# A change to a kernel

A Trainium2 kernel in raw Bass. Each change is traced through the code before it is run; then its result is given, and at the end why.

## The inputs

The reference program's inputs, by name, type and shape:

~~~text
x: float32 [4, 512, 512]
ctx_1024: float32 [4, 512, 256]
g_xattn: float32 [2]
g_ffn: float32 [2]
L0_xattn_in_proj_w: float32 [512, 256]
L0_xattn_conv_w: float32 [512, 1, 4]
L0_xattn_conv_b: float32 [512]
L0_xattn_x_proj_w: float32 [48, 512]
L0_xattn_dt_proj_w: float32 [512, 16]
L0_xattn_dt_proj_b: float32 [512]
L0_xattn_A_log: float32 [512, 16]
L0_xattn_D: float32 [512]
L0_ffn_w1: float32 [2048, 512]
L0_ffn_w2: float32 [512, 2048]
L1_xattn_Wq: float32 [128, 256]
L1_xattn_bq: float32 [128]
L1_xattn_Wk: float32 [128, 256]
L1_xattn_bk: float32 [128]
L1_ffn_proj1: float32 [2048, 512]
L1_ffn_proj1_bias: float32 [2048]
L1_ffn_proj2: float32 [512, 2048]
L1_ffn_proj2_bias: float32 [512]
L1_ffn_gate_w: float32 [512, 8]
~~~

## The kernel

This version passes the check below. Parts that the changes do not touch are left out, as marked.

~~~python
from contextlib import ExitStack
import numpy as np
import concourse.bass as bass
from concourse import mybir
F32 = mybir.dt.float32
BF16 = mybir.dt.bfloat16
ALU = mybir.AluOpType
ACT = mybir.ActivationFunctionType
AX = mybir.AxisListType
P = 128
B = 4
L = 512
D = 512
C = 256
FF = 2048
NS = 16
R = 16
TAPS = 4
T = L // P
J = D // P
KC = C // P
FT = FF // P
FC = FF // 512
HALF = 2
W = HALF * L
HN = NS * (J // HALF)
SCANBUFS = 3
DECAYBUFS = 3
RING = 4
PAD = TAPS - 1
LN_EPS = 1e-5
Q_EPS = 1e-5
MAGIC = 1.5 * 2.0 ** 23
SLOTS = 15
PC_CONVW, PC_CONVB, PC_DTB, PC_D, PC_ALOG = 0, TAPS, TAPS + 1, TAPS + 2, TAPS + 3
PC_N = TAPS + 3 + NS
SCAN_SLOTS = {4: (0, None), 5: (1, 2), 6: (3, 4), 7: (5, 6), 8: (7, 8), 9: (9, 10), 10: (11, 12), 11: (13, 14), 12: (15, None)}
QK_SLOT = 5
ATT_SLOTS = {6: 0, 7: 1, 8: 2, 9: 3}
ATT_LAST_SLOT = 10
ZSTAT_SLOT = 10
ZS_SLOT = 12
GATE_SLOT = 13
QUANT_SLOT = 14
DT_BANKS = (0, 1, 5, 6)
FFN_UP = {5: (None, 0), **{6 + i: (2 * i + 1, 2 * i + 2) for i in range(FT // 2 - 1)}, 13: (FT - 1, None)}
FFN_DOWN = {6: (0, None), **{7 + i: (2 * i + 1, 2 * i + 2) for i in range(FT // 2 - 1)}, 14: (None, FT - 1)}
def state_at(slot, which):
    return SCAN_SLOTS[slot][which] if slot in SCAN_SLOTS else None
class Tally:
    def __init__(self, sem, per):
        self.sem, self.per, self.n = sem, per, 0
    def start(self):
        assert self.n in (0, self.per), (self.n, self.per)
        self.n = 0
    def link(self, eng, b, ins):
        self.n += 1
        ins.then_inc(self.sem, 1)
        eng.wait_ge(self.sem, b * self.per + self.n)
def program(nc, x_d, ctxT_d, ipw_d, xpw_d, dtw_d, pch_d, w1_d, w2_d, wqk_d, bqk_d, ffn_d, b1_d, b2_d, gate_d,
            ident_d, identb_d, pick_d, out_d):
    with ExitStack() as ctx:
        def sb(name, shape, dt=F32):
            return ctx.enter_context(nc.sbuf_tensor(name, shape, dt))
        def sem(name):
            return ctx.enter_context(nc.semaphore(name))
        banks = [ctx.enter_context(nc.psum_tensor(f"bank{i}", [P, 512], F32)) for i in range(8)]
        ident = sb("ident", [P, P])
        identb = sb("identb", [P, P], BF16)
        pick = sb("pick", [P, 2 * NS], BF16)
        ones = sb("ones", [P, P])
        expo = sb("expo", [P, 2])
        ipw = sb("ipw", [P, KC, D])
        xpw = sb("xpw", [P, J, P])
        dtw = sb("dtw", [R, D])
        pch = sb("pch", [P, J, PC_N])
        a_neg = sb("a_neg", [P, J, NS])
# ... lines 78 to 80 left out
        b2 = sb("b2", [P, D])
        gates = sb("gates", [P, 4])
        w1q = sb("w1q", [P, J, FF], BF16)
        w2q = sb("w2q", [P, FT, D], BF16)
        wsum = sb("wsum", [P, 2])
        wstat = sb("wstat", [P, 2, 4])
        ring = sb("ring", [P, RING, 2 * D])
        ctxT = sb("ctxT", [P, KC, L])
# ... lines 89 to 94 left out
        work = sb("work", [P, SCANBUFS, HALF, L])
# ... lines 96 to 108 left out
        stage = sb("stage", [P, 4 * FF])
# ... lines 110 to 117 left out
        zs = (xn, qk)
        fst = sb("fst", [P, T, 24])
        bf_bank = [banks[i][:, :].bitcast(BF16) for i in range(8)]
        s_const = sem("s_const")
        s_stage = sem("s_stage")
        s_ctx = sem("s_ctx")
        s_x = sem("s_x")
# ... lines 125 to 127 left out
        s_ones = sem("s_ones")
        s_aneg = sem("s_aneg")
        s_gates = sem("s_gates")
        s_b2 = sem("s_b2")
        s_wsq = sem("s_wsq")
        s_wmean = sem("s_wmean")
        s_wms = sem("s_wms")
        s_wstat = sem("s_wstat")
        s_wscaled = sem("s_wscaled")
        s_wq = sem("s_wq")
        s_pad = sem("s_pad")
        s_inproj = sem("s_inproj")
        s_inprojc = sem("s_inprojc")
# ... lines 141 to 160 left out
        s_scan = sem("s_scan")
        s_hc = sem("s_hc")
        s_acc = sem("s_acc")
        s_qkmm = sem("s_qkmm")
        s_qk = sem("s_qk")
        s_emm = sem("s_emm")
        s_emax = sem("s_emax")
# ... lines 168 to 174 left out
        s_y = sem("s_y")
# ... lines 176 to 209 left out
        pool_f = Tally(sem("pool_f"), 2 * T)
        dve_w = Tally(sem("dve_w"), 0)
        consts = (
            (ipw[:], ipw_d.rearrange("(k p) e -> p k e", p=P)),
            (pch[:], pch_d.rearrange("(j p) c -> p j c", p=P)),
            (xpw[:], xpw_d.rearrange("(k p) e -> p k e", p=P)),
            (gates[:], gate_d), (dtw[:], dtw_d), (pick[:], pick_d), (ident[:], ident_d), (identb[:], identb_d),
            (bqk[:], bqk_d), (b1[:], b1_d), (b2[:], b2_d),
            (wqk[:, :, 0, :], wqk_d[0].rearrange("(k p) e -> p k e", p=P)),
            (wqk[:, :, 1, :], wqk_d[1].rearrange("(k p) e -> p k e", p=P)),
        )
        const_wait = len(consts) * 16
        carried = {e: sem(f"s_carried_{e}") for e in ("dve", "pool")}
        def carry_wait(eng, name):
            eng.sem_inc(carried[name], 1)
        block = ctx.enter_context(nc.Block())
        @block.sync
        def _(sp):
            def load_ring(slot, f):
                sp.dma_start(ring[:, slot, :], ffn_d[f]).then_inc(s_ring[slot], 16)
            sp.dma_start(ctxT[:], ctxT_d[0].rearrange("(k p) l -> p k l", p=P)).then_inc(s_ctx, 16)
            for dst, src in consts:
                sp.dma_start(dst, src).then_inc(s_const, 16)
            sp.dma_start(xres[:], x_d[0].rearrange("(t p) d -> p t d", p=P)).then_inc(s_x, 16)
            sp.dma_start(stage[:].rearrange("p (k f) -> p k f", k=J),
# ... lines 235 to 240 left out
            def load_context(b):
                sp.wait_ge(s_qkmm, (b - 1) * 2 + 2)
                sp.dma_start(ctxT[:], ctxT_d[b].rearrange("(k p) l -> p k l", p=P)).then_inc(s_ctx, 16)
# ... lines 244 to 266 left out
        def _(pe):
# ... lines 268 to 275 left out
            def bcast_next(b, slot, which, i):
                n = state_at(slot, which)
                if n is not None and n + 1 < NS:
                    scan_bcast(b, n + 1, i)
            def att_transpose(b, j):
                pe.wait_ge(s_eprob, b * J + j + 1)
                for k in range(J):
                    last = pe.transpose(banks[1][:, k * P:(k + 1) * P], ex[:, k * P:(k + 1) * P], ident[:])
                last.then_inc(s_eT, 1)
# ... lines 285 to 332 left out
            def q_transposes(b, ts):
                for t in ts:
                    pe.wait_ge(s_q1, b * T + t + 1)
                    if t:
                        pe.wait_ge(s_qT, b * T + t)
                    else:
                        pe.wait_ge(s_x1, b * T + T - 1)
                    for k in range(J):
                        last = pe.transpose(bf_bank[1][:, k * P:(k + 1) * P], q1[:, t % 2, k * P:(k + 1) * P], identb[:])
                    last.then_inc(s_q1T, 1)
# ... lines 343 to 422 left out
                                     start=f == 0, stop=f == FT - 1)
                last.then_inc(s_fmm2, 1)
            def middle(b, m, prev, scans, rest):
                if rest:
                    up1(b, 3, range(FC - 1))
                    down1(b, 1)
                    up1(b, 3, (FC - 1,))
                    norm_transpose(b, 0)
                    transpose_h(b, 2)
                if scans:
                    low_rank(m)
                if rest:
                    down1(b, 2)
                    norm_transpose(b, 1)
                    transpose_h(b, 3)
                if scans:
                    step_sizes(m, prev)
                if rest:
                    attend(b, 0)
                    down1(b, 3)
                if scans:
                    scan_bcast(m, 0, 0)
                if rest:
                    norm_transpose(b, 2)
                    attend(b, 1)
                if scans:
                    scan_bcast(m, 0, 1)
                if rest:
                    norm_transpose(b, 3)
                    attend(b, 2)
            def pass_(b, scans, rest=True):
                m, prev = (b + 1, b) if rest else (0, None)
                for slot in range(SLOTS):
# ... lines 456 to 502 left out
                        if slot == 5:
                            norm_transpose(b, 7)
                        f_up(b, ups[1])
                    if scans:
                        bcast_next(m, slot, 1, 0)
                        if slot == GATE_SLOT:
                            gate_transposes(m, (2, 3))
# ... lines 510 to 514 left out
                            q_transposes(m, (0, 1))
                    if rest:
                        f_down(b, downs[1])
                    if scans and slot == QUANT_SLOT:
                        q_transposes(m, (2, 3))
            def weights(slot):
                if slot == 4:
                    weight_mean(0)
                if slot == 9:
                    weight_mean(1)
            def weight_mean(i):
                pe.wait_ge(s_wsq, i + 1)
                pe.matmul(banks[3][:, i:i + 1], ones[:], wsum[:, i:i + 1], start=True, stop=True).then_inc(s_wmean, 1)
            pe.wait_ge(s_const, const_wait)
            pe.wait_ge(s_ones, 2)
            pass_(None, True, rest=False)
            pe.wait_ge(s_wq, 8)
            with pe.Fori(0, B - 1) as i:
# ... lines 533 to 535 left out
        def _(act):
# ... lines 537 to 607 left out
                    act.wait_ge(s_dbuP, prev * NS + NS)
                copy_bc(b, 0, i)
            def middle(b, m, prev, scans, rest):
                if rest:
                    gelu1(b, 3)
                    norm_copy(b, 0)
                    h_copy(b, 2)
                if scans:
                    low_rank_copy(m, prev)
                if rest:
                    norm_copy(b, 1)
                    h_copy(b, 3)
                if scans:
                    softplus(m, prev)
                    first_copy(m, prev, 0)
                if rest:
                    norm_copy(b, 2)
                if scans:
                    first_copy(m, prev, 1)
                if rest:
                    norm_copy(b, 3)
# ... lines 629 to 685 left out
            def pass_(b, scans, rest=True):
                m, prev = (b + 1, b) if rest else (0, None)
                for slot in range(SLOTS):
# ... lines 689 to 718 left out
                    if rest:
                        if slot < 2:
                            h_copy(b, slot)
                    else:
                        weights(slot)
                    if scans:
                        if slot == 1:
# ... lines 726 to 745 left out
                        if slot == QUANT_SLOT:
                            q_copy(m, range(T))
            def weights(slot):
                if slot == 4:
                    square(0, w1q[:].rearrange("p a b -> p (a b)"))
                if 5 <= slot < 7:
                    quantise(0, 2 * (slot - 5))
                    quantise(0, 2 * (slot - 5) + 1)
                if slot == 9:
                    square(1, w2q[:].rearrange("p a b -> p (a b)"))
                if 10 <= slot < 14:
                    quantise(1, slot - 10)
            act.wait_ge(s_const, const_wait)
            act.activation(gates[:], gates[:], ACT.Tanh).then_inc(s_gates, 1)
            act.activation(a_neg[:], pch[:, :, PC_ALOG:], ACT.Exp).then_inc(s_aneg, 1)
            act.wait_ge(s_aneg, 1)
            act.activation(a_neg[:], a_neg[:], ACT.Copy, scale=-1.0).then_inc(s_aneg, 1)
            act.wait_ge(s_aneg, 2)
            act.wait_ge(s_gates, 1)
            def square(i, junk):
                act.wait_ge(s_stage, 16 * (i + 1))
                act.activation(junk, stage[:], ACT.Square, accum_out=wsum[:, i:i + 1]).then_inc(s_wsq, 1)
                act.wait_ge(s_wsq, i + 1)
            def quantise(i, c):
                dst = (w1q if i == 0 else w2q)[:].rearrange("p a b -> p (a b)")
                act.wait_ge(s_wscaled, 4 * i + c + 1)
                act.activation(dst[:, c * FF:(c + 1) * FF], stage[:, c * FF:(c + 1) * FF], ACT.Copy,
                               bias=-MAGIC).then_inc(s_wq, 1)
            pass_(None, True, rest=False)
            with act.Fori(0, B - 1) as i:
                pass_(i, True)
            pass_(B - 1, False)
        @block.vector
        def _(dve):
            def half_step(b, n, p):
                s = 2 * n + p
                js = slice(p * HALF, (p + 1) * HALF)
                w3 = work[:, s % SCANBUFS, :, :]
                flat = w3.rearrange("p a l -> p (a l)")
                if p == 0:
                    dve.wait_ge(s_bcc, b * 2 * NS + 2 * n + 1)
                    if s >= SCANBUFS:
                        dve.wait_ge(s_acc, b * HN + s - SCANBUFS + 1)
                    dve.tensor_tensor(w3, du[:, js, :], bcast[:, n % 2, :].unsqueeze(1).broadcast_to([P, HALF, L]),
                                      ALU.mult).then_inc(s_dbu, 1)
                    dve.wait_ge(s_dbu, b * NS + n + 1)
                else:
                    dve.wait_ge(s_dbuP, b * NS + n + 1)
                dve.wait_ge(s_decay, b * HN + s + 1)
                dve.tensor_tensor_scan(flat, decay[:, s % DECAYBUFS, :, :].rearrange("p a l -> p (a l)"), flat, 0.0,
                                       ALU.mult, ALU.add).then_inc(s_scan, 1)
                dve.wait_ge(s_scan, b * HN + s + 1)
                dve.wait_ge(s_bcc, b * 2 * NS + 2 * n + 2)
                dve.tensor_tensor(w3, w3, ccast[:, n % 2, :].unsqueeze(1).broadcast_to([P, HALF, L]),
                                  ALU.mult).then_inc(s_hc, 1)
            def convolve(b, j):
                if j == 0:
                    dve_p.start()
                dve.wait_ge(s_inprojc, b * J + j + 1)
                for k in range(TAPS - 1):
                    ins = dve.scalar_tensor_tensor(u[:, j, :], xpad[:, j % 2, k:k + L], pch[:, j, k:k + 1],
                                                   u[:, j, :], ALU.mult, ALU.add)
                    if k < TAPS - 2:
                        dve_p.link(dve, b, ins)
                    else:
                        ins.then_inc(s_conv, 1)
# ... lines 812 to 833 left out
                dve.wait_ge(s_dt, b * 2 + p + 1)
                dve.tensor_tensor(du[:, js, :], dt[:, js, :], u[:, js, :], ALU.mult).then_inc(s_du, 1)
            def middle(b, m, scans, rest):
                if rest:
                    h_scale(b, 2)
                    norm_apply(b, 0)
                    h_quant(b, 2)
                    second(b, 1)
                    h_scale(b, 3)
                if scans:
                    split(m)
                if rest:
                    norm_apply(b, 1)
                    h_quant(b, 3)
                    second(b, 2)
                if scans:
                    softplus_max(m)
                if rest:
                    norm_apply(b, 2)
                if scans:
                    softplus_tmp(m)
                if rest:
                    second(b, 3)
                    third(b, 0)
                if scans:
                    softplus_sum(m, 0)
                if rest:
                    norm_apply(b, 3)
                if scans:
                    softplus_sum(m, 1)
            def half(b, slot, which, p):
                if state_at(slot, which) is not None:
                    half_step(b, state_at(slot, which), p)
            def energy_max(b, slot):
                if slot in ATT_SLOTS:
                    j = ATT_SLOTS[slot]
                    dve.wait_ge(s_emm, b * J + j + 1)
                    dve.tensor_reduce(ast[:, j, 0:1], banks[1][:], AX.X, ALU.max, negate=True).then_inc(s_emax, 1)
            def mixer_last(b, prev, slot):
                if slot == ZSTAT_SLOT:
                    dve.wait_ge(s_x, b * 16 + 16)
                    for j in range(J):
                        dve_m.link(dve, b, dve.bn_stats(zst[:, j, 0:6], xres[:, j, :]))
                        carry_wait(dve, "dve")
                        dve.bn_aggr(zst[:, j, 6:8], zst[:, j, 0:6]).then_inc(s_zst, 1)
                if slot in ATT_SLOTS:
                    att_probs(b, slot)
                if slot == GATE_SLOT:
                    for p in range(2):
                        js = slice(p * HALF, (p + 1) * HALF)
                        dve.wait_ge(s_zs, b * J + (p + 1) * HALF)
                        dve.wait_ge(s_acc, b * HN + HN - 1 + p)
                        dve.tensor_tensor(u[:, js, :], u[:, js, :], zs[p][:, :, :], ALU.mult).then_inc(s_y, 1)
                    for t in range(T):
                        first_sum(b, t)
                        if t == T - 2:
                            quantise(b, 0)
                if slot == QUANT_SLOT:
                    for t in range(1, T):
                        quantise(b, t)
# ... lines 894 to 901 left out
            def quantise(b, t):
                st = mst[:, t, :]
                dve.wait_ge(s_x1rs, b * T + t + 1)
                if t:
                    dve.wait_ge(s_q1, b * T + t)
                dve_m.link(dve, b, dve.tensor_scalar(x1n, xres[:, t, :], st[:, 6:7], st[:, 9:10],
                                                     ALU.subtract, ALU.mult))
                dve_m.link(dve, b, dve.tensor_reduce(st[:, 10:11], x1n, AX.X, ALU.max, apply_absolute_value=True))
                dve_m.link(dve, b, dve.tensor_scalar(st[:, 11:12], st[:, 10:11], Q_EPS, 1.0 / 127.0,
                                                     ALU.max, ALU.mult))
                dve_m.link(dve, b, dve.reciprocal(st[:, 12:13], st[:, 11:12]))
                dve.tensor_scalar(st[:, 13:14], st[:, 11:12], wstat[:, 0, 2:3], None, ALU.mult)
                dve_m.link(dve, b, dve.tensor_scalar(x1n, x1n, st[:, 12:13], MAGIC, ALU.mult, ALU.add))
                if t >= 2:
                    dve.wait_ge(s_q1T, b * T + t - 1)
                dve.tensor_scalar(q1[:, t % 2, :], x1n, MAGIC, 127.0, ALU.subtract, ALU.min).then_inc(s_q1, 1)
# ... lines 918 to 922 left out
            def norm(b, i):
                t = i % T
                st = fst[:, t, 8:18]
                dve_f.link(dve, b, dve.bn_stats(st[:, 0:6], xb[:, t, :]))
                carry_wait(dve, "dve")
                dve.bn_aggr(st[:, 6:8], st[:, 0:6]).then_inc(s_lnst, 1)
            def norm_apply(b, i):
                t = i % T
                st = fst[:, t, 8:18]
                dve.wait_ge(s_lnrs, b * 2 * T + i + 1)
                if i >= 2:
                    dve.wait_ge(s_xnT, b * 2 * T + i - 1)
                dve.tensor_scalar(xn[:, i % 2, :], xb[:, t, :], st[:, 6:7], st[:, 9:10],
                                  ALU.subtract, ALU.mult).then_inc(s_xn, 1)
            def h_scale(b, t):
                st = fst[:, t, :]
                dve.wait_ge(s_gelu, b * T * FC + (t + 1) * FC)
                dve_f.link(dve, b, dve.tensor_reduce(st[:, 0:1], h[t % 2], AX.X, ALU.max, apply_absolute_value=True))
                dve_f.link(dve, b, dve.tensor_scalar(st[:, 1:2], st[:, 0:1], Q_EPS, 1.0 / 127.0, ALU.max, ALU.mult))
                dve.reciprocal(st[:, 2:3], st[:, 1:2]).then_inc(s_hsc, 1)
            def h_quant(b, t):
                dve.wait_ge(s_hr, b * T + t + 1)
                if t:
                    dve.wait_ge(s_hqT, b * 2 * T + 2 * t)
                dve.tensor_scalar(hq[:], h[t % 2], MAGIC, 127.0, ALU.subtract, ALU.min).then_inc(s_hq, 1)
# ... lines 948 to 971 left out
            dve.sem_inc(s_x4, 1)
            dve.memset(decay[:, :, :, 0:1], 0.0).then_inc(s_pad, 1)
            dve.wait_ge(s_pad, 2)
            dve.wait_ge(s_const, const_wait)
            dve.wait_ge(s_gates, 1)
            dve.tensor_scalar(b2[:], b2[:], gates[:, 3:4], None, ALU.mult).then_inc(s_b2, 1)
            def weight_scale(i, c):
                w = stage[:, c * FF:(c + 1) * FF]
                dve.wait_ge(s_wstat, i + 1)
                dve_w.link(dve, 0, dve.tensor_scalar(w, w, wstat[:, i, 1:2], 1.0, ALU.mult, ALU.min))
                dve.tensor_scalar(w, w, -1.0, MAGIC, ALU.max, ALU.add).then_inc(s_wscaled, 1)
            def weight_mean(i):
                dve.wait_ge(s_wmean, i + 1)
                dve.tensor_scalar(wstat[:, i, 0:1], banks[3][:, i:i + 1], 1.0 / (FF * D), Q_EPS,
                                  ALU.mult, ALU.max).then_inc(s_wms, 1)
            def weights(slot):
                if slot == 4:
                    weight_mean(0)
                if 5 <= slot < 7:
                    weight_scale(0, 2 * (slot - 5))
                    weight_scale(0, 2 * (slot - 5) + 1)
                if slot == 9:
                    weight_mean(1)
                if 10 <= slot < 14:
                    weight_scale(1, slot - 10)
            def pass_(b, scans, rest=True):
                m, prev = (b + 1, b) if rest else (0, None)
                if rest:
                    dve_f.start()
                if scans:
                    dve_m.start()
                for slot in range(SLOTS):
                    if slot == 3:
                        middle(b, m, scans, rest)
                    if rest:
                        if slot < 2:
                            h_scale(b, slot)
                        if slot == 4:
                            third(b, 1)
                            norm_apply(b, 4)
                        if slot == 5:
                            norm_apply(b, 6)
                    if scans:
                        if slot == 0:
                            convolve(m, 0)
                        if slot == 1:
                            convolve(m, 2)
                        half(m, slot, 0, 0)
                    if rest:
                        if slot < 2:
                            h_quant(b, slot)
                        if slot == 1:
                            second(b, 0)
                        if slot == 4:
                            third(b, 2)
                            third(b, 3)
                    else:
                        weights(slot)
                    if scans:
                        if slot == 0:
                            convolve(m, 1)
                        if slot == 1:
                            convolve(m, 3)
                        half(m, slot, 0, 1)
                        energy_max(m, slot)
                    if rest:
                        if slot == 4:
                            norm_apply(b, 5)
                        if slot == 5:
                            norm_apply(b, 7)
                    if scans:
                        half(m, slot, 1, 0)
                        half(m, slot, 1, 1)
                        mixer_last(m, prev, slot)
                    if rest and slot == SLOTS - 1:
                        fourth(b)
# ... lines 1048 to 1052 left out
        def _(pool):
            def softplus_log(b):
                for p in range(2):
                    pool.wait_ge(s_sptmp, b * 2 + p + 1)
                    pool.tensor_tensor(sptmp[p], work[:, p, :, :], sptmp[p], ALU.subtract).then_inc(s_log, 1)
            def start_sum(b):
                for j in range(J):
                    if j % HALF == 0:
                        pool.wait_ge(s_du, b * 2 + j // HALF + 1)
                    carry_wait(pool, "pool")
                    pool.tensor_scalar(u[:, j, :], u[:, j, :], pch[:, j, PC_D:PC_D + 1], 1.0,
                                       ALU.mult, ALU.mult).then_inc(s_accin, 1)
                pool.wait_ge(s_accin, b * J + J)
                state_input(b, 0)
            def middle(b, m, scans, rest):
                if rest:
                    h_round(b, 2)
                    norm(b, 1)
                    h_round(b, 3)
                    norm(b, 2)
                if scans:
                    softplus_log(m)
                if rest:
                    norm(b, 3)
                    norm(b, 4)
                if scans:
                    start_sum(m)
            def rsqrt(tally, b, tmp, var, eps, out, last=None):
                carry_wait(pool, "pool")
                tally.link(pool, b, pool.tensor_scalar(tmp, var, eps, 1.0, ALU.add, ALU.mult))
                ins = pool.tensor_tensor(out, tmp, expo[:, 0:1], ALU.pow)
                if last is None:
                    tally.link(pool, b, ins)
                else:
                    ins.then_inc(last, 1)
            def state_input(b, n):
                s = 2 * n + 1
                pool.wait_ge(s_bcc, b * 2 * NS + 2 * n + 1)
                if s >= SCANBUFS:
                    pool.wait_ge(s_acc, b * HN + s - SCANBUFS + 1)
                pool.tensor_tensor(work[:, s % SCANBUFS, :, :], du[:, HALF:, :],
                                   bcast[:, n % 2, :].unsqueeze(1).broadcast_to([P, HALF, L]), ALU.mult)\
                    .then_inc(s_dbuP, 1)
            def accumulate(b, n, p):
                s = 2 * n + p
                js = slice(p * HALF, (p + 1) * HALF)
                pool.wait_ge(s_hc, b * HN + s + 1)
                if s >= 2:
                    pool.wait_ge(s_acc, b * HN + s - 1)
                pool.tensor_tensor(u[:, js, :], u[:, js, :], work[:, s % SCANBUFS, :, :], ALU.add).then_inc(s_acc, 1)
            def half(b, slot, which, p):
                n = state_at(slot, which)
                if n is not None:
                    accumulate(b, n, p)
                    if p == 0 and n + 1 < NS:
                        state_input(b, n + 1)
            def mixer_last(b, slot):
                if slot == ZSTAT_SLOT:
                    for j in range(J):
                        st = zst[:, j, :]
                        pool.wait_ge(s_zst, b * J + j + 1)
                        rsqrt(pool_m, b, st[:, 8:9], st[:, 7:8], LN_EPS, st[:, 9:10])
                        carry_wait(pool, "pool")
                        pool.tensor_scalar(st[:, 10:11], st[:, 6:7], st[:, 9:10], -1.0, ALU.mult,
                                           ALU.mult).then_inc(s_zrs, 1)
                if slot == GATE_SLOT:
                    for t in range(T):
                        st = mst[:, t, :]
                        pool.wait_ge(s_x1st, b * T + t + 1)
                        rsqrt(pool_m, b, st[:, 8:9], st[:, 7:8], LN_EPS, st[:, 9:10], s_x1rs)
            def norm(b, i):
                st = fst[:, i % T, 8:18]
                pool.wait_ge(s_lnst, b * 2 * T + i + 1)
                rsqrt(pool_f, b, st[:, 8:9], st[:, 7:8], LN_EPS, st[:, 9:10], s_lnrs)
            def h_round(b, t):
                pool.wait_ge(s_hsc, b * T + t + 1)
                carry_wait(pool, "pool")
                pool.tensor_scalar(h[t % 2], h[t % 2], fst[:, t, 2:3], MAGIC, ALU.mult, ALU.add).then_inc(s_hr, 1)
            def bias(b, t):
                pool.wait_ge(s_xn, b * 2 * T + T + t + 1)
                if t == 0:
                    pool.wait_ge(s_b2, 1)
                pool.tensor_tensor(xb[:, t, :], xb[:, t, :], b2[:], ALU.add).then_inc(s_x3b, 1)
            pool.memset(expo[:, 0:1], -0.5).then_inc(pool_s.sem, 1)
            pool.memset(expo[:, 1:2], 0.5).then_inc(s_ones, 1)
            pool.wait_ge(pool_s.sem, 1)
            pool.wait_ge(s_ones, 2)
            pool_s.n = 1
            pool.wait_ge(s_const, const_wait)
            def weight_rms(i):
                st = wstat[:, i, :]
                pool.wait_ge(s_wms, i + 1)
                pool_s.link(pool, 0, pool.tensor_tensor(st[:, 1:2], st[:, 0:1], expo[:, 0:1], ALU.pow))
                pool_s.link(pool, 0, pool.tensor_tensor(st[:, 2:3], st[:, 0:1], expo[:, 1:2], ALU.pow))
                if i == 0:
                    pool.sem_inc(s_wstat, 1)
                else:
                    pool.wait_ge(s_gates, 1)
                    carry_wait(pool, "pool")
                    pool.tensor_scalar(st[:, 3:4], st[:, 2:3], 1.0, gates[:, 2:3], ALU.mult, ALU.mult)\
                        .then_inc(s_wstat, 1)
            def weights(slot):
                if slot == 4:
                    weight_rms(0)
                if slot == 9:
                    weight_rms(1)
            def pass_(b, scans, rest=True):
                m = b + 1 if rest else 0
                if rest:
                    pool_f.start()
                if scans:
                    pool_m.start()
                for slot in range(SLOTS):
                    if slot == 3:
                        middle(b, m, scans, rest)
                    if rest:
                        if slot < 2:
                            h_round(b, slot)
                        if slot == 4:
                            norm(b, 5)
                        if slot == 5:
                            bias(b, 2)
                    else:
                        weights(slot)
                    if scans:
                        half(m, slot, 0, 0)
                    if rest:
                        if slot == 1:
                            norm(b, 0)
                        if slot == 4:
                            norm(b, 6)
                            norm(b, 7)
                            bias(b, 0)
                        if slot == 5:
                            bias(b, 3)
                    if scans:
                        half(m, slot, 0, 1)
                    if rest:
                        if slot == 4:
                            bias(b, 1)
                    if scans:
                        half(m, slot, 1, 0)
                        half(m, slot, 1, 1)
                        mixer_last(m, slot)
            pass_(None, True, rest=False)
            with pool.Fori(0, B - 1) as i:
                pass_(i, True)
            pass_(B - 1, False)
def kernel(x, ctx_1024, g_xattn, g_ffn, L0_xattn_in_proj_w, L0_xattn_conv_w, L0_xattn_conv_b, L0_xattn_x_proj_w,
# ... lines 1202 to 1209 left out
    rank, rest = xp[:R].T, xp[R:].T
# ... lines 1211 to 1239 left out
    args = [nc.dram_tensor(name, a.shape, mybir.dt.from_np(a.dtype), kind="ExternalInput").ap()
            for name, a in arrays.items()]
    out = nc.dram_tensor("out_dram", (B, L, D), F32, kind="ExternalOutput").ap()
# ... lines 1243 to 1246 left out
~~~

## The check

Each version is built for the chip and then run in the instruction-level simulator with its race detector on. The run must end, and the outputs must be finite and agree with the reference within bounds. A version can fail by a data race, a semaphore race, a deadlock, NaN or inf, wrong values, a read of memory that it has not written, or a refusal by the build. The simulator fills memory that was never written with NaN and refuses most reads of bytes that still belong to an earlier tile.

## Change 1, to the kernel above

~~~diff
--- before.py
+++ after.py
@@ -42,6 +42,7 @@
 ZS_SLOT = 12
 GATE_SLOT = 13
 QUANT_SLOT = 14
+SUM_BANKS = (4, 5)
 DT_BANKS = (0, 1, 5, 6)
 FFN_UP = {5: (None, 0), **{6 + i: (2 * i + 1, 2 * i + 2) for i in range(FT // 2 - 1)}, 13: (FT - 1, None)}
 FFN_DOWN = {6: (0, None), **{7 + i: (2 * i + 1, 2 * i + 2) for i in range(FT // 2 - 1)}, 14: (None, FT - 1)}
@@ -118,6 +119,7 @@
         zs = (xn, qk)
         fst = sb("fst", [P, T, 24])
         bf_bank = [banks[i][:, :].bitcast(BF16) for i in range(8)]
+        s_first = sem("s_first")
         s_const = sem("s_const")
         s_stage = sem("s_stage")
         s_ctx = sem("s_ctx")
@@ -161,6 +163,7 @@
         s_scan = sem("s_scan")
         s_hc = sem("s_hc")
         s_acc = sem("s_acc")
+        s_sum = sem("s_sum")
         s_qkmm = sem("s_qkmm")
         s_qk = sem("s_qk")
         s_emm = sem("s_emm")
@@ -210,8 +213,6 @@
         pool_f = Tally(sem("pool_f"), 2 * T)
         dve_w = Tally(sem("dve_w"), 0)
         consts = (
-            (ipw[:], ipw_d.rearrange("(k p) e -> p k e", p=P)),
-            (pch[:], pch_d.rearrange("(j p) c -> p j c", p=P)),
             (xpw[:], xpw_d.rearrange("(k p) e -> p k e", p=P)),
             (gates[:], gate_d), (dtw[:], dtw_d), (pick[:], pick_d), (ident[:], ident_d), (identb[:], identb_d),
             (bqk[:], bqk_d), (b1[:], b1_d), (b2[:], b2_d),
@@ -219,6 +220,11 @@
             (wqk[:, :, 1, :], wqk_d[1].rearrange("(k p) e -> p k e", p=P)),
         )
         const_wait = len(consts) * 16
+        first_consts = (
+            (ipw[:], ipw_d.rearrange("(k p) e -> p k e", p=P)),
+            (pch[:], pch_d.rearrange("(j p) c -> p j c", p=P)),
+        )
+        first_wait = len(first_consts) * 16
         carried = {e: sem(f"s_carried_{e}") for e in ("dve", "pool")}
         def carry_wait(eng, name):
             eng.sem_inc(carried[name], 1)
@@ -228,6 +234,8 @@
             def load_ring(slot, f):
                 sp.dma_start(ring[:, slot, :], ffn_d[f]).then_inc(s_ring[slot], 16)
             sp.dma_start(ctxT[:], ctxT_d[0].rearrange("(k p) l -> p k l", p=P)).then_inc(s_ctx, 16)
+            for dst, src in first_consts:
+                sp.dma_start(dst, src).then_inc(s_first, 16)
             for dst, src in consts:
                 sp.dma_start(dst, src).then_inc(s_const, 16)
             sp.dma_start(xres[:], x_d[0].rearrange("(t p) d -> p t d", p=P)).then_inc(s_x, 16)
@@ -277,6 +285,14 @@
                 n = state_at(slot, which)
                 if n is not None and n + 1 < NS:
                     scan_bcast(b, n + 1, i)
+            def sum_half(slot, which):
+                n = state_at(slot, which)
+                if n is not None:
+                    pe.wait_ge(s_hc, 2 * n + 2)
+                    for q in range(HALF):
+                        last = pe.matmul(banks[SUM_BANKS[q]][:], ident[:], work[:, (2 * n + 1) % SCANBUFS, q, :],
+                                         start=n == 0, stop=n == NS - 1)
+                    last.then_inc(s_sum, 1)
             def att_transpose(b, j):
                 pe.wait_ge(s_eprob, b * J + j + 1)
                 for k in range(J):
@@ -423,6 +439,9 @@
                                      start=f == 0, stop=f == FT - 1)
                 last.then_inc(s_fmm2, 1)
             def middle(b, m, prev, scans, rest):
+                if not rest:
+                    pe.wait_ge(s_const, const_wait)
+                    pe.wait_ge(s_ones, 2)
                 if rest:
                     up1(b, 3, range(FC - 1))
                     down1(b, 1)
@@ -503,6 +522,8 @@
                         if slot == 5:
                             norm_transpose(b, 7)
                         f_up(b, ups[1])
+                    else:
+                        sum_half(slot, 0)
                     if scans:
                         bcast_next(m, slot, 1, 0)
                         if slot == GATE_SLOT:
@@ -515,6 +536,8 @@
                             q_transposes(m, (0, 1))
                     if rest:
                         f_down(b, downs[1])
+                    else:
+                        sum_half(slot, 1)
                     if scans and slot == QUANT_SLOT:
                         q_transposes(m, (2, 3))
             def weights(slot):
@@ -525,8 +548,7 @@
             def weight_mean(i):
                 pe.wait_ge(s_wsq, i + 1)
                 pe.matmul(banks[3][:, i:i + 1], ones[:], wsum[:, i:i + 1], start=True, stop=True).then_inc(s_wmean, 1)
-            pe.wait_ge(s_const, const_wait)
-            pe.wait_ge(s_ones, 2)
+            pe.wait_ge(s_first, first_wait)
             pass_(None, True, rest=False)
             pe.wait_ge(s_wq, 8)
             with pe.Fori(0, B - 1) as i:
@@ -608,6 +630,8 @@
                     act.wait_ge(s_dbuP, prev * NS + NS)
                 copy_bc(b, 0, i)
             def middle(b, m, prev, scans, rest):
+                if not rest:
+                    set_up()
                 if rest:
                     gelu1(b, 3)
                     norm_copy(b, 0)
@@ -755,13 +779,14 @@
                     square(1, w2q[:].rearrange("p a b -> p (a b)"))
                 if 10 <= slot < 14:
                     quantise(1, slot - 10)
-            act.wait_ge(s_const, const_wait)
-            act.activation(gates[:], gates[:], ACT.Tanh).then_inc(s_gates, 1)
-            act.activation(a_neg[:], pch[:, :, PC_ALOG:], ACT.Exp).then_inc(s_aneg, 1)
-            act.wait_ge(s_aneg, 1)
-            act.activation(a_neg[:], a_neg[:], ACT.Copy, scale=-1.0).then_inc(s_aneg, 1)
-            act.wait_ge(s_aneg, 2)
-            act.wait_ge(s_gates, 1)
+            def set_up():
+                act.wait_ge(s_const, const_wait)
+                act.activation(gates[:], gates[:], ACT.Tanh).then_inc(s_gates, 1)
+                act.activation(a_neg[:], pch[:, :, PC_ALOG:], ACT.Exp).then_inc(s_aneg, 1)
+                act.wait_ge(s_aneg, 1)
+                act.activation(a_neg[:], a_neg[:], ACT.Copy, scale=-1.0).then_inc(s_aneg, 1)
+                act.wait_ge(s_aneg, 2)
+                act.wait_ge(s_gates, 1)
             def square(i, junk):
                 act.wait_ge(s_stage, 16 * (i + 1))
                 act.activation(junk, stage[:], ACT.Square, accum_out=wsum[:, i:i + 1]).then_inc(s_wsq, 1)
@@ -771,20 +796,23 @@
                 act.wait_ge(s_wscaled, 4 * i + c + 1)
                 act.activation(dst[:, c * FF:(c + 1) * FF], stage[:, c * FF:(c + 1) * FF], ACT.Copy,
                                bias=-MAGIC).then_inc(s_wq, 1)
+            act.wait_ge(s_first, first_wait)
             pass_(None, True, rest=False)
             with act.Fori(0, B - 1) as i:
                 pass_(i, True)
             pass_(B - 1, False)
         @block.vector
         def _(dve):
-            def half_step(b, n, p):
+            def half_step(b, prev, n, p):
                 s = 2 * n + p
                 js = slice(p * HALF, (p + 1) * HALF)
                 w3 = work[:, s % SCANBUFS, :, :]
                 flat = w3.rearrange("p a l -> p (a l)")
                 if p == 0:
                     dve.wait_ge(s_bcc, b * 2 * NS + 2 * n + 1)
-                    if s >= SCANBUFS:
+                    if s >= SCANBUFS and prev is None:
+                        dve.wait_ge(s_sum, (s - SCANBUFS + 1) // 2)
+                    elif s >= SCANBUFS:
                         dve.wait_ge(s_acc, b * HN + s - SCANBUFS + 1)
                     dve.tensor_tensor(w3, du[:, js, :], bcast[:, n % 2, :].unsqueeze(1).broadcast_to([P, HALF, L]),
                                       ALU.mult).then_inc(s_dbu, 1)
@@ -834,6 +862,8 @@
                 dve.wait_ge(s_dt, b * 2 + p + 1)
                 dve.tensor_tensor(du[:, js, :], dt[:, js, :], u[:, js, :], ALU.mult).then_inc(s_du, 1)
             def middle(b, m, scans, rest):
+                if not rest:
+                    gate_bias()
                 if rest:
                     h_scale(b, 2)
                     norm_apply(b, 0)
@@ -861,9 +891,9 @@
                     norm_apply(b, 3)
                 if scans:
                     softplus_sum(m, 1)
-            def half(b, slot, which, p):
+            def half(b, prev, slot, which, p):
                 if state_at(slot, which) is not None:
-                    half_step(b, state_at(slot, which), p)
+                    half_step(b, prev, state_at(slot, which), p)
             def energy_max(b, slot):
                 if slot in ATT_SLOTS:
                     j = ATT_SLOTS[slot]
@@ -883,6 +913,10 @@
                         js = slice(p * HALF, (p + 1) * HALF)
                         dve.wait_ge(s_zs, b * J + (p + 1) * HALF)
                         dve.wait_ge(s_acc, b * HN + HN - 1 + p)
+                        if prev is None and p:
+                            for q in range(HALF):
+                                dve_w.link(dve, 0, dve.tensor_tensor(u[:, HALF + q, :], u[:, HALF + q, :],
+                                                                     banks[SUM_BANKS[q]][:], ALU.add))
                         dve.tensor_tensor(u[:, js, :], u[:, js, :], zs[p][:, :, :], ALU.mult).then_inc(s_y, 1)
                     for t in range(T):
                         first_sum(b, t)
@@ -972,9 +1006,11 @@
             dve.sem_inc(s_x4, 1)
             dve.memset(decay[:, :, :, 0:1], 0.0).then_inc(s_pad, 1)
             dve.wait_ge(s_pad, 2)
-            dve.wait_ge(s_const, const_wait)
-            dve.wait_ge(s_gates, 1)
-            dve.tensor_scalar(b2[:], b2[:], gates[:, 3:4], None, ALU.mult).then_inc(s_b2, 1)
+            dve.wait_ge(s_first, first_wait)
+            def gate_bias():
+                dve.wait_ge(s_const, const_wait)
+                dve.wait_ge(s_gates, 1)
+                dve.tensor_scalar(b2[:], b2[:], gates[:, 3:4], None, ALU.mult).then_inc(s_b2, 1)
             def weight_scale(i, c):
                 w = stage[:, c * FF:(c + 1) * FF]
                 dve.wait_ge(s_wstat, i + 1)
@@ -1016,7 +1052,7 @@
                             convolve(m, 0)
                         if slot == 1:
                             convolve(m, 2)
-                        half(m, slot, 0, 0)
+                        half(m, prev, slot, 0, 0)
                     if rest:
                         if slot < 2:
                             h_quant(b, slot)
@@ -1032,7 +1068,7 @@
                             convolve(m, 1)
                         if slot == 1:
                             convolve(m, 3)
-                        half(m, slot, 0, 1)
+                        half(m, prev, slot, 0, 1)
                         energy_max(m, slot)
                     if rest:
                         if slot == 4:
@@ -1040,8 +1076,8 @@
                         if slot == 5:
                             norm_apply(b, 7)
                     if scans:
-                        half(m, slot, 1, 0)
-                        half(m, slot, 1, 1)
+                        half(m, prev, slot, 1, 0)
+                        half(m, prev, slot, 1, 1)
                         mixer_last(m, prev, slot)
                     if rest and slot == SLOTS - 1:
                         fourth(b)
@@ -1055,7 +1091,7 @@
                 for p in range(2):
                     pool.wait_ge(s_sptmp, b * 2 + p + 1)
                     pool.tensor_tensor(sptmp[p], work[:, p, :, :], sptmp[p], ALU.subtract).then_inc(s_log, 1)
-            def start_sum(b):
+            def start_sum(b, prev):
                 for j in range(J):
                     if j % HALF == 0:
                         pool.wait_ge(s_du, b * 2 + j // HALF + 1)
@@ -1063,8 +1099,8 @@
                     pool.tensor_scalar(u[:, j, :], u[:, j, :], pch[:, j, PC_D:PC_D + 1], 1.0,
                                        ALU.mult, ALU.mult).then_inc(s_accin, 1)
                 pool.wait_ge(s_accin, b * J + J)
-                state_input(b, 0)
-            def middle(b, m, scans, rest):
+                state_input(b, prev, 0)
+            def middle(b, m, prev, scans, rest):
                 if rest:
                     h_round(b, 2)
                     norm(b, 1)
@@ -1076,7 +1112,7 @@
                     norm(b, 3)
                     norm(b, 4)
                 if scans:
-                    start_sum(m)
+                    start_sum(m, prev)
             def rsqrt(tally, b, tmp, var, eps, out, last=None):
                 carry_wait(pool, "pool")
                 tally.link(pool, b, pool.tensor_scalar(tmp, var, eps, 1.0, ALU.add, ALU.mult))
@@ -1085,27 +1121,32 @@
                     tally.link(pool, b, ins)
                 else:
                     ins.then_inc(last, 1)
-            def state_input(b, n):
+            def state_input(b, prev, n):
                 s = 2 * n + 1
                 pool.wait_ge(s_bcc, b * 2 * NS + 2 * n + 1)
                 if s >= SCANBUFS:
-                    pool.wait_ge(s_acc, b * HN + s - SCANBUFS + 1)
+                    pool.wait_ge(s_acc, n if prev is None else b * HN + s - SCANBUFS + 1)
                 pool.tensor_tensor(work[:, s % SCANBUFS, :, :], du[:, HALF:, :],
                                    bcast[:, n % 2, :].unsqueeze(1).broadcast_to([P, HALF, L]), ALU.mult)\
                     .then_inc(s_dbuP, 1)
-            def accumulate(b, n, p):
+            def accumulate(b, prev, n, p):
                 s = 2 * n + p
                 js = slice(p * HALF, (p + 1) * HALF)
+                if prev is None and p:
+                    if n == NS - 1:
+                        pool.wait_ge(s_sum, NS)
+                        pool.sem_inc(s_acc, NS)
+                    return
                 pool.wait_ge(s_hc, b * HN + s + 1)
-                if s >= 2:
-                    pool.wait_ge(s_acc, b * HN + s - 1)
+                if n:
+                    pool.wait_ge(s_acc, n if prev is None else b * HN + s - 1)
                 pool.tensor_tensor(u[:, js, :], u[:, js, :], work[:, s % SCANBUFS, :, :], ALU.add).then_inc(s_acc, 1)
-            def half(b, slot, which, p):
+            def half(b, prev, slot, which, p):
                 n = state_at(slot, which)
                 if n is not None:
-                    accumulate(b, n, p)
+                    accumulate(b, prev, n, p)
                     if p == 0 and n + 1 < NS:
-                        state_input(b, n + 1)
+                        state_input(b, prev, n + 1)
             def mixer_last(b, slot):
                 if slot == ZSTAT_SLOT:
                     for j in range(J):
@@ -1157,14 +1198,14 @@
                 if slot == 9:
                     weight_rms(1)
             def pass_(b, scans, rest=True):
-                m = b + 1 if rest else 0
+                m, prev = (b + 1, b) if rest else (0, None)
                 if rest:
                     pool_f.start()
                 if scans:
                     pool_m.start()
                 for slot in range(SLOTS):
                     if slot == 3:
-                        middle(b, m, scans, rest)
+                        middle(b, m, prev, scans, rest)
                     if rest:
                         if slot < 2:
                             h_round(b, slot)
@@ -1175,7 +1216,7 @@
                     else:
                         weights(slot)
                     if scans:
-                        half(m, slot, 0, 0)
+                        half(m, prev, slot, 0, 0)
                     if rest:
                         if slot == 1:
                             norm(b, 0)
@@ -1186,13 +1227,13 @@
                         if slot == 5:
                             bias(b, 3)
                     if scans:
-                        half(m, slot, 0, 1)
+                        half(m, prev, slot, 0, 1)
                     if rest:
                         if slot == 4:
                             bias(b, 1)
                     if scans:
-                        half(m, slot, 1, 0)
-                        half(m, slot, 1, 1)
+                        half(m, prev, slot, 1, 0)
+                        half(m, prev, slot, 1, 1)
                         mixer_last(m, slot)
             pass_(None, True, rest=False)
             with pool.Fori(0, B - 1) as i:
~~~

### Trace

1. Hunks in order.
- `SUM_BANKS = (4, 5)`: two PSUM banks.
- New semaphores `s_first`, `s_sum`.
- `ipw`, `pch` leave `consts` (13 to 11 entries, `const_wait` 176) for `first_consts` (`first_wait` 32), loaded by SP on `s_first`.
- PE `sum_half`: identity matmuls of `work[:, (2n+1)%3, q, :]` into banks 4 and 5, incrementing `s_sum`, first pass only.
- PE, ACT and DVE start on `s_first`; their `s_const` waits move into `middle` (`set_up`, `gate_bias`).
- DVE `half_step`: waits on `s_sum` when `prev is None`.
- DVE `mixer_last`: adds banks 4 and 5 into `u[:, 2:4]` in the first pass.
- Pool `state_input`, `accumulate`: new `s_acc` thresholds in the first pass; odd halves are skipped; a final `sem_inc(s_acc, NS)`.

2. Build legality. The matmul has fp32 `ident` [128,128] stationary, fp32 [128,512] moving, and a 512-column fp32 output, which is exactly one bank. The Trainium skill, page "PSUM — Partial Sum Buffer", allows a VectorE instruction at most one PSUM tensor input; the new add has one. No SBUF is added. `dve_w` has `per` 0 and is only linked with b=0, so its waits count 1, 2, ... through `weight_scale` and the new adds, and `start()` is never called on it. Nothing printed gives the build a reason to refuse.

3. Constants before `middle`. Does any engine read a `consts` tensor in slots 0 to 2 of the first pass? DVE `convolve` reads `pch`, covered by `dve.wait_ge(s_first, first_wait)`. PE `weight_mean` reads `ones` at slot 4, after `pe.wait_ge(s_ones, 2)` in `middle`, provided PE calls `middle` at slot 3 as DVE and Pool do. `gates` is read by DVE behind `s_gates` and by Pool behind `s_gates`. The PE and ACT bodies for slots 0 to 2 (`project`, `project_copy`, `silu_u`) are left out and cannot be judged. `s_first` has two DMAs and the wait is for the full 32, so it means both have landed. Pool lost its cover for `pch`, since `s_const` no longer counts it, but `start_sum` waits `s_du`, which DVE raises after its own `s_first` wait. That chain closes it.

4. Buffer map of `work`, with s = 2n+p and buffer s%3: s=0→0, 1→1, 2→2, 3→0, 4→1, 5→2. In the first pass even s is read by Pool `accumulate`, odd s by PE `sum_half`.

5. DVE overwrite, p=0, first pass: `dve.wait_ge(s_sum, (s - SCANBUFS + 1) // 2)`. At n=2, s=4, buffer 1 last held s=1 (n=0, odd); the wait is 1, raised by `sum_half` for n=0. At n=8, s=16, the earlier s=13 is n=6, and the wait is 7. At n=15, s=30, the earlier s=27 is n=13, and the wait is 14. The increment sits on the last matmul; the Trainium skill, page "TensorE: Matmul & The Clock Gate", states that matmuls start and end in program order, so it covers q=0 too. At n=1, s=2, there is no wait, as before.

6. Pool overwrite, `state_input`: s=2n+1, earlier s-3=2(n-1), read by Pool's own add for n-1. In the first pass `s_acc` rises once per p=0 add, so after the add for n-1 it is n. The wait is `n`: 1 at n=1, 15 at n=15. Exact. `accumulate` p=0 waits `n` for the prior write of `u[:, 0:2]`, also exact. For later passes `if n:` equals `s >= 2`.

7. PE read: `pe.wait_ge(s_hc, 2 * n + 2)`. DVE raises `s_hc` once per half, so s=2n+1 gives 2n+2. Batch 0 has no offset, and `sum_half` runs only when `rest` is false.

8. Deadlock? Slot 5 holds states (1, 2). PE issues `sum_half(5,0)` (needs `s_hc` 4), then `bcast_next(m,5,1,0)` for state 3, then `sum_half(5,1)` (needs `s_hc` 6). DVE half s=3 needs `s_bcc` 4 (state 1, broadcast in slot 4) and `s_dbuP` 2. Half s=4 needs state 2's broadcast and `s_sum` 1 from slot 4. The `bcast_next(…, 0, i)` calls are in left-out lines; the ones before line 503 precede `sum_half(slot,0)`. `s_hc` 6 needs state 2's copies, and the printed `bcast_next(m, slot, 1, 0)` concerns state 3. Among printed lines no cycle forms. The exact order of the unseen calls is not decidable.

9. `s_acc` total. After the first pass: 16 from adds plus 16 from `sem_inc` is 32 = HN, so batch 1's `b * HN + ...` thresholds still line up.

10. The jump. `accumulate` for n=15, p=0 does the add with `then_inc(s_acc, 1)` (15→16 on completion). `half` then skips `state_input` because n+1 = NS. The next call, p=1, issues `pool.wait_ge(s_sum, NS)` and `pool.sem_inc(s_acc, NS)`. Is the `sem_inc` ordered after the add's completion? No wait on `s_acc >= 16` stands between them. The Trainium skill, page "PSUM — Partial Sum Buffer", says a sequencer instruction waits only for earlier instructions to be dispatched, not completed. `s_sum` 16 comes from PE after `s_hc` 32, which comes from DVE half s=31; that half waits `s_dbuP` 16, from `state_input(15)`, issued before this add. The chain therefore does not include the add for n=15. The two last increments are unordered.

11. The DVE waits at `GATE_SLOT`: `dve.wait_ge(s_acc, b * HN + HN - 1 + p)`, 31 for p=0 and 32 for p=1.
- Add first: 15→16→32. Both waits are met by the jump; 31 is a value the semaphore never holds.
- `sem_inc` first: 15→31→32. The wait for 31 is met while the add into `u[:, 0:2]` is in flight, and DVE multiplies `u[:, 0:2]` by `zs[0]` against it.

So the wait for 31 can be met by different sets of increments, and in neither does it imply the Pool add has finished. Does another wait cover it? `s_zs` comes from unseen ACT code; Pool's printed `s_zrs` increments are at slot 10, before slot 12, so they do not follow the add. No printed line closes this.

12. Remaining places. For p=1, 32 needs both increments, so it implies `s_sum` 16, and the reads of banks 4 and 5 follow the last matmul. The arithmetic is `u*D` plus the sum of 16 terms, as before. Bank 5 is in `DT_BANKS`; its readers in `softplus` are left out, though `s_hc` 2 follows `s_du` and `s_dt`. Whether banks 4 and 5 are used by unseen code in slots 4 to 13 of the first pass, or rewritten in the next pass before the adds finish, is not decidable. Batch 1's first writes to `work` buffer 1, last read by PE at s=31, lie in `softplus`, also left out.

13. Weighing. The one fault that follows from printed lines is in steps 10 and 11: an unordered pair of increments on `s_acc` and a wait for 31 that either order meets. It is present on every schedule. The data race on `u[:, 0:2]` is its consequence and comes one instruction later, at the multiply, so it ranks second. An earlier fault in unseen code remains possible. The expectation is a semaphore race at `dve.wait_ge(s_acc, 31)` in the first pass, with a data race as the next most likely report.

Verdict before the run: it fails with a semaphore race (chance of passing: 17 in 100).

### Result

The version failed with a data race.

~~~text
RaceCondition: Single-core race (core 0)
READ(u) without proper synchronization with prior op WRITE(u) which is Pool instruction #62, but this READ is only synchronized with Pool instructions through #61.
Prior Instruction I-4587 :  PL TensorTensor wait:S[s_acc]>=15 out=[dt.float32@u_set:[[2048, 128], [1, 1024]]] in=[dt.float32@u_set:[[2048, 128], [1, 1024]], dt.float32@work_set:[[3072, 128], [1, 1024]]] op=AluOpType.add  update:S[s_acc]++1
Current Instruction I-3342 : DVE TensorTensor wait:S[s_acc]>=31 out=[dt.float32@u_set:[[2048, 128], [1, 1024]]] in=[dt.float32@u_set:[[2048, 128], [1, 1024]], dt.float32@xn_set:[[1024, 128], [1, 1024]]] op=AluOpType.mult  update:S[s_y]++1
~~~

## Trying a fix

Steps 10 and 11 found this fault. Pool #62 (I-4587, `wait:S[s_acc]>=15`) is the add for n=15; I-3342, with `>=31`, is the DVE multiply by `zs[0]`. Its cover ends at #61, likely `state_input(15)`. The jump needs a Pool wait for `s_acc` 16 first.

~~~diff
--- before.py
+++ after.py
@@ -1136,4 +1136,5 @@
                     if n == NS - 1:
                         pool.wait_ge(s_sum, NS)
+                        pool.wait_ge(s_acc, NS)
                         pool.sem_inc(s_acc, NS)
                     return
~~~

The sixteen adds alone bring `s_acc` to 16, so the new wait can be met, and the jump to 32 then follows the last add. DVE's waits for 31 and 32 both need that jump. The total stays HN, and no cycle forms, since the add needs nothing from the jump. The remaining risk is a second fault at banks 4 and 5 or `work` buffer 1, whose other users are left out; a pass is still more likely than not. Chance of passing: 77 in 100.

The patched version passed the check.

The patched version passed, which confirms the Pool wait before the jump; it was not run on a chip. The patch cures the fault and keeps all of the change. It holds Pool's `sem_inc`, and so the release of DVE's p=0 multiply, until the last add ends. "The jump needs a Pool wait" is too strong: in the first pass, a DVE threshold of 32 for p=0 would also require the add's increment.

## Why change 1 failed

The rule comes from the code's arithmetic: a wait orders a write only if its threshold cannot be reached without that write's increment or one ordered after the write. Before the change every increment came from an add, and Pool's adds finish in queue order, so the add for s=30 was itself the increment that made 31.

A chip is exposed too (not run): by the rule of the skill's PSUM page that step 10 cites, the multiply may overlap the add.

The trace in hindsight. Steps 10 and 11 found the lines and the order 15→31→32. Step 11's "in neither does it imply the Pool add has finished" is wrong for the order 15→16→32, in which the add has finished before the wait is met; the wait proves nothing about the add because the other order is open too. Step 13 ranked the reports wrongly: it put the data race second because it "comes one instruction later, at the multiply". The message shows the wait carried on the multiply itself, so no instruction lies between them. The add's increment is indeed ordered neither after the wait for 31 nor after the `sem_inc` that the wait counts; but the check reported the unordered access to `u`. The patched version orders the jump after the add, which removes both.

The counts in steps 1, 5, 6, 7 and 9 hold.

To carry over. When a change replaces per-instruction increments by one bulk `sem_inc`, recount every wait on that semaphore with each engine increment that is not ordered before the bulk one still outstanding. If the threshold is reached without it, that wait does not order the guarded access, and another wait must; here none did, and the check reported a data race.
